# Per-sample diffusion, masked attention pooling, selected linear, adapter and layer normalisation

A Trainium2 kernel in raw Bass, and a series of changes to it. Each change is traced through the code, then its result is given.

Each `program(b, n, q)` call runs the back end of sample `b` beside the front end of sample `n`, and `run` makes these calls for all samples, most of them inside `eng.Fori`. The front end diffuses and scores eight blocks of 128 rows, pools them, and prepares the split weights of the linear layer and the adapter; the back end runs eight tiles through the linear layer, the adapter and the normalisation. For each tile the tensor engine fills one of three `ys` banks, the scalar engine keeps `x3`, the vector engine takes statistics and writes `o_sb`, Pool computes `rstd`, the scalar engine scales, Pool adds `x3`, and a DMA stores the tile. Small rings indexed by the tile number hold the intermediate values. Counting semaphores order every hand-over between engines, with `fin_done` and `stored` given a starting credit for the first pass over the rings.

## The inputs

The reference program's inputs, by name, type and shape:

~~~text
x: float32 [8, 1024, 512]
condB_zX: float32 [8]
condB_zY: float32 [8]
condB_zR: float32 [8]
itok_B_0_2: int32 [8]
itok_B_0_7: int32 [8]
itok_B_0_6: int32 [8]
L1_cond_W1: float32 [512, 128]
L1_cond_b1: float32 [128]
L1_cond_v: float32 [128]
L2_cond_weight: float32 [8, 512, 512]
L2_cond_bias: float32 [8, 512]
L3_cond_down_w: float32 [8, 512, 128]
L3_cond_down_b: float32 [8, 128]
L3_cond_up_w: float32 [8, 128, 512]
L3_cond_up_b: float32 [8, 512]
L3_cond_ln_g: float32 [8, 512]
L3_cond_ln_b: float32 [8, 512]
~~~

## The kernel

This version passes the check below. Parts that the changes do not touch are left out, as marked.

~~~python
from contextlib import ExitStack
import numpy as np
import concourse.bass as bass
from concourse import mybir
F32 = mybir.dt.float32
F32R = mybir.dt.float32r
I32 = mybir.dt.int32
ALU = mybir.AluOpType
ACT = mybir.ActivationFunctionType
AX = mybir.AxisListType
P = 128
BIG = -1.0e30
EPS = 1e-5
TABLE = 7
Z_X, Z_Y, CENTRE, MINUS_R, IS_PREFIX, IS_POSTFIX, IS_CLOZE = range(7)
def wait_past(eng, sem, count):
    if isinstance(count, int) and count <= 0:
        return
    eng.wait_ge(sem, count)
class Chain:
    def __init__(self, sem, per_batch):
        self.sem, self.per_batch, self.n, self.base = sem, per_batch, 0, 0
    def start(self, batch):
        self.n, self.base = 0, batch * self.per_batch
    def mark(self, ins):
        ins.then_inc(self.sem, 1)
        self.n += 1
        return self.n
    def wait(self, eng, n=None):
        eng.wait_ge(self.sem, self.base + (self.n if n is None else n))
    def end(self):
        assert self.n == self.per_batch, (self.n, self.per_batch)
def build(nc, x, condB_zX, condB_zY, condB_zR, itok_B_0_2, itok_B_0_7, itok_B_0_6,
          L1_W1, L1_b1, L1_v, L2_w, L2_b, L3_dw, L3_db, L3_uw, L3_ub, L3_g, L3_b, out):
    B, S, D = x.shape
    A = L1_W1.shape[1]
    NJ = S // P
    KD = D // P
    NC = NJ // 2
    NSUB, NPROF = L2_w.shape[0], L3_dw.shape[0]
    assert A == P and NJ == 8 and KD == 4
    HALF = S // 2
    NB = NJ * NJ
    MASK = P + NB + NJ
    YB, XB, OB = 3, 3, 4
    with ExitStack() as ctx:
        def sb(name, shape, dt=F32):
            return ctx.enter_context(nc.sbuf_tensor(name, shape, dt))
        def ps(name, cols):
            return ctx.enter_context(nc.psum_tensor(name, [P, cols], F32))
        def sem(name):
            return ctx.enter_context(nc.semaphore(name))
        ident = sb("ident", [P, P])
        masks = sb("masks", [P, 3, MASK])
        bias_rows_f = sb("bias_rows_f", [P, P])
        bias_rows_on = sb("bias_rows_on", [P, P], F32R)
        ones = sb("ones", [P, P])
        v_rep = sb("v_rep", [P, P])
        v_col = sb("v_col", [P, 1])
        b1_col = sb("b1_col", [P, 1])
        w1 = sb("w1", [P, KD, A])
        raw3 = sb("raw3", [P, 3, B])
        iota_i = sb("iota_i", [P, NJ], I32)
        tok_i = sb("tok_i", [P, B], I32)
        tok_f = sb("tok_f", [P, B])
        table = sb("table", [P, TABLE, B])
        xn = sb("xn", [P, 2, 2, D + 2])
        xu = sb("xu", [P, 2, 2, D])
        xd = sb("xd", [P, 2, 2, D])
        x1 = sb("x1", [P, NJ, D])
        cur = sb("cur", [P, TABLE])
        mask = sb("mask", [P, MASK])
        pn = sb("pn", [P, S])
        th_pt = sb("th_pt", [P, NJ, P + 1])
# ... lines 75 to 77 left out
        prod = sb("prod", [P, 2, NJ, NJ])
        x2f = sb("x2f", [P, 2, S])
        x1t, x2h, x2l = [], [], []
        for q in range(2):
            with nc.sbuf_tensor(f"x1t{q}", [P, KD, S], F32) as a:
                x1t.append(a)
            x2l.append(sb(f"x2l{q}", [P, KD, S], F32R))
            x2h.append(sb(f"x2h{q}", [P, KD, S], F32R))
        wn = sb("wn", [P, KD, D])
        wth = sb("wth", [P, KD, D], F32R)
        wtl = sb("wtl", [P, KD, D], F32R)
        wd = sb("wd", [P, KD, P])
        vh = sb("vh", [P, KD, P], F32R)
        vl = sb("vl", [P, KD, P], F32R)
        wu = sb("wu", [P, D])
        wuh = sb("wuh", [P, D], F32R)
        wul = sb("wul", [P, D], F32R)
        b_col = sb("b_col", [P, KD])
        bd_col = sb("bd_col", [P, 1])
        bz = sb("bz", [P, 1])
        rows = sb("rows", [P, 3, D])
        bias = sb("bias", [P, 2, D], F32R)
        g_in = sb("g_in", [P, D])
        g_row = sb("g_row", [P, D])
        zf = x2f[:, 0, :]
        zh = sb("zh", [P, S], F32R)
        zl = sb("zl", [P, S], F32R)
        x3 = sb("x3", [P, XB, D])
        o_sb = sb("o_sb", [P, OB, D])
        stats = sb("stats", [P, OB, 6])
        mv = sb("mv", [P, OB, 2])
        ve = sb("ve", [P, OB])
        minus_half = sb("minus_half", [P, 1])
        rstd = sb("rstd", [P, OB])
        carrier = sb("carrier", [P, 1])
        ys = [ps(f"y{i}", D) for i in range(YB)]
        NF = 5
        front_ps = ctx.enter_context(nc.psum_tensor("front_ps", [P, NF, 512], F32))
        pair_a = front_ps[:, 0:2, :].rearrange("p b n -> p (b n)")
        pair_b = front_ps[:, 2:4, :].rearrange("p b n -> p (b n)")
        cbank = front_ps[:, 4, :]
        SN, ZG = cbank[:, 0:NJ], cbank[:, NJ:2 * NJ]
        BZ = pair_a[:, 512:513]
        GROUPS = ((0, 3), (3, 6), (6, 8))
        GROUP_BANK = ((0, 1, 2), (3, 4, 2))
        NG = len(GROUPS)
        off = [0]
        def cols(n):
            off[0] += n
            return small[:, off[0] - n:off[0]]
        MI = cols(NJ)
        MDIAG, MCAR, M, NEGM = cols(NJ), cols(NJ), cols(NJ), cols(NJ)
        KM = cols(NB)
        ARG = cols(2 * NJ + NB)
        EX = cols(2 * NJ + NB)
        E_ROW, KAP, ALH = EX[:, 0:NJ], EX[:, NJ:NJ + NB], EX[:, NJ + NB:]
        ZD, CC, ZT, RZ, AL = cols(NJ), cols((KD + 1) * NJ), cols(NJ), cols(NJ), cols(NJ)
        ZT2 = cols(NJ)
        const_in = sem("const_in")
        const_made = sem("const_made")
        table_made = sem("table_made")
        cur_ready = sem("cur_ready")
        wt_loaded = sem("wt_loaded")
        row_loaded = sem("row_loaded")
        up_loaded = sem("up_loaded")
        halo = sem("halo")
        c_done = sem("c_done")
# ... lines 145 to 166 left out
        p_mm = sem("p_mm")
        x2s = sem("x2s")
        x2h_ready = sem("x2h_ready")
        x2l_ready = sem("x2l_ready")
        wn_ready = sem("wn_ready")
        v_ps = sem("v_ps")
# ... lines 173 to 178 left out
        wtl_ready = sem("wtl_ready")
        wuh_ready = sem("wuh_ready")
        wul_ready = sem("wul_ready")
        row_sum_ready = sem("row_sum_ready")
        bias_h = sem("bias_h")
        bias_ready = sem("bias_ready")
        g_ready = sem("g_ready")
        z_ps = sem("z_ps")
        zf_ready = sem("zf_ready")
# ... lines 188 to 191 left out
        y_free = sem("y_free")
        mv_ready = sem("mv_ready")
        ve_ready = sem("ve_ready")
        rstd_ready = sem("rstd_ready")
        scaled = sem("scaled")
        fin_done = sem("fin_done")
        dve_front = sem("dve_front")
# ... lines 199 to 201 left out
        x_loaded = [sem("x_loaded0"), sem("x_loaded1")]
        stored = [sem(f"stored{i}") for i in range(OB)]
        CREDIT = NJ
        CONST_DMAS, CONST_MADE = 7, 4
        X_DMAS = [6] + [3] * (NC - 2) + [6]
        def x_count(n, c):
            return n * 16 * sum(X_DMAS[c % 2::2]) + 16 * sum(X_DMAS[c % 2:c + 1:2])
        def before(t, ring):
            return t - ring if t >= ring else max(u for u in range(NJ) if u % ring == t % ring) - NJ
        def half(h):
            return slice(h * HALF, (h + 1) * HALF)
        def blk(j):
            return slice(j * P, (j + 1) * P)
        DIFFUSE_AT = ((0, 1), (2,), (3,), (), (), (), (), ())
        def run(eng, program):
            program(None, 0, 0)
            with eng.Fori(0, B - 2, 2) as i:
                program(i, i + 1, 1)
                program(i + 1, i + 2, 0)
            program(B - 2, B - 1, 1)
            program(B - 1, None, 0)
        block = ctx.enter_context(nc.Block())
        @block.sync
        def _(sp):
            def col(a):
                return a.rearrange("(p o) -> p o", o=1)
            def spread(a):
                return a.rearrange("(o b) -> o b", o=1).to_broadcast([P, B])
            def load_constants():
                sp.dma_start(w1[:, :, :], L1_W1.rearrange("(k p) a -> p k a", p=P)).then_inc(const_in, 16)
                sp.dma_start(b1_col[:, :], col(L1_b1)).then_inc(const_in, 16)
                sp.dma_start(v_col[:, :], col(L1_v)).then_inc(const_in, 16)
                for q, z in enumerate((condB_zX, condB_zY, condB_zR)):
                    sp.dma_start(raw3[:, q, :], spread(z)).then_inc(const_in, 16)
                sp.dma_start(tok_i[:, :], spread(itok_B_0_2)).then_inc(const_in, 16)
# ... lines 237 to 239 left out
                def get(dst, lo, hi):
                    src = x[bass.ds(n, 1), lo:hi, :]
                    if hi - lo == size:
                        src = src.rearrange("b (j p) d -> p (b j) d", p=P)
                    else:
                        src = src.rearrange("b p d -> p (b d)")
                    sp.dma_start(dst, src).then_inc(x_loaded[sl], 16)
# ... lines 247 to 262 left out
            def token(tok, n, count):
                return sp.value_load(tok.rearrange("(o b) -> o b", o=1)[:, bass.ds(n, 1)],
                                     min_val=0, max_val=count - 1)
            def load_weights(n):
# ... lines 267 to 280 left out
                for q, (a, i) in enumerate(((L2_b, subject), (L3_b, profile), (L3_ub, profile))):
                    sp.dma_start(rows[:, q, :], a[bass.ds(i, 1), :].to_broadcast([P, D])
                                 ).then_inc(row_loaded, 16)
                wait_past(sp, wul_ready, n)
                wait_past(sp, g_ready, n)
                sp.dma_start(wu[:, :], L3_uw[bass.ds(profile, 1), :, :].rearrange("s p h -> p (s h)")
                             ).then_inc(up_loaded, 16)
                sp.dma_start(g_in[:, :], L3_g[bass.ds(profile, 1), :].to_broadcast([P, D])
                             ).then_inc(up_loaded, 16)
            def front(n):
                load_x(n, 0)
                load_x(n, 1)
                load_weights(n)
                load_x(n, 2)
                load_x(n, 3)
# ... lines 296 to 300 left out
        def _(pool):
            own = [0]
            def link(ins):
                own[0] += 1
                ins.then_inc(pool_own, 1)
                pool.wait_ge(pool_own, own[0])
            def constants():
# ... lines 308 to 321 left out
                link(pool.tensor_copy(count[0], iota_i[:, :]))
                link(pool.tensor_scalar(count[1], count[0], -1.0, float(S + 1), ALU.mult, ALU.add))
                pool.memset(count[2], float(S - 1)).then_inc(const_made, 1)
                link(pool.memset(ones[:, :], 1.0))
# ... lines 326 to 329 left out
                pool.wait_ge(const_in, 16 * CONST_DMAS)
                pool.tensor_scalar(v_rep[:, :], ones[:, :], v_col[:, 0:1], 0.0, ALU.mult,
                                   ALU.add).then_inc(const_made, 2)
            def neighbours(n, c):
                sl = c % 2
                pool.wait_ge(x_loaded[sl], x_count(n, c))
                pool.tensor_tensor(xu[:, sl, :, :], xu[:, sl, :, :], xd[:, sl, :, :],
                                   ALU.add).then_inc(pool_b, 1)
                pool.wait_ge(halo, NC * n + c + 1)
                pool.wait_ge(pool_b, NC * n + c + 1)
                pool.tensor_tensor(xd[:, sl, :, :], xn[:, sl, :, 0:D], xn[:, sl, :, 2:D + 2],
                                   ALU.add).then_inc(pool_a, 1)
            def sum_rows(n):
                pool.wait_ge(row_loaded, 48 * n + 48)
                pool.tensor_tensor(rows[:, 0, :], rows[:, 0, :], rows[:, 1, :],
                                   ALU.add).then_inc(row_sum_ready, 1)
                pool.tensor_tensor(rows[:, 2, :], rows[:, 2, :], rows[:, 1, :],
                                   ALU.subtract).then_inc(row_sum_ready, 1)
            def bias_rest(n):
                pool.wait_ge(wul_ready, n + 1)
                pool.wait_ge(x2l_ready, KD * n + KD)
                wait_past(pool, fin_done, NJ * n + CREDIT)
                pool.wait_ge(row_sum_ready, 2 * n + 2)
                pool.wait_ge(bias_h, n + 1)
                rest = bias[64:P, :, :]
                pool.tensor_tensor(rest, rows[64:P, 0:3:2, :], rest.bitcast(F32),
                                   ALU.subtract).then_inc(bias_ready, 1)
                pool.wait_ge(bias_ready, n + 1)
            def root(b, t):
                r = t % OB
                pool.wait_ge(ve_ready, NJ * b + t + 1)
                pool.tensor_tensor(rstd[:, r:r + 1], ve[:, r:r + 1], minus_half[:, :],
                                   ALU.pow).then_inc(rstd_ready, 1)
            def finish(b, t):
                o = o_sb[:, t % OB, :]
                pool.wait_ge(scaled, NJ * b + t + 1)
                pool.wait_ge(x3_ready, NJ * b + t + 1)
                pool.tensor_tensor(o, o, x3[:, t % XB, :], ALU.add).then_inc(fin_done, 1)
            def rest_up(n):
                pool.wait_ge(wuh_ready, n + 1)
                pool.tensor_tensor(wul[:, :], wu[:, :], wuh[:, :].bitcast(F32),
                                   ALU.subtract).then_inc(wul_ready, 1)
            def rest_x2(n, q, k):
                pool.wait_ge(x2h_ready, KD * n + k + 1)
                pool.wait_ge(x2s, NG * (KD * n + k + 1))
                pool.tensor_tensor(x2l[q][:, k, :], x2f[:, k % 2, :], x2h[q][:, k, :].bitcast(F32),
                                   ALU.subtract).then_inc(x2l_ready, 1)
            def program(b, n, q):
                for t in range(NJ):
                    if n is not None:
                        for c in DIFFUSE_AT[t]:
                            neighbours(n, c)
                    if n is not None and t == 3:
                        sum_rows(n)
                    if n is not None and t == 7:
                        for k in range(3):
                            rest_x2(n, q, k)
                    if b is not None and t >= 1:
                        root(b, t - 1)
                        finish(b, t - 1)
                if n is not None:
                    rest_x2(n, q, 3)
                if b is not None:
                    root(b, NJ - 1)
                    finish(b, NJ - 1)
                if n is not None:
                    rest_up(n)
                    bias_rest(n)
            constants()
            run(pool, program)
        @block.tensor
        def _(pe):
            mm = pe.matmul
            def split_product(dst, parts, first, last):
                for q, (lhs, rhs) in enumerate(parts):
                    ins = mm(dst, lhs, rhs, start=first and q == 0, stop=last and q == len(parts) - 1,
                             skip_group_check=True)
                return ins
            def transpose_x1(n, c):
                pe.wait_ge(l0_done, NC * n + c + 1)
                wait_past(pe, *((wtl_ready, 2 * n), (wtl_ready, 2 * n), (x1t_ready, NC * n + 1),
                                (x1t_ready, NC * n + 2))[c])
                pair = (pair_a, pair_b)[c % 2]
                for k in range(KD):
                    for j in range(2):
                        ins = pe.transpose(pair[:, k * 2 * P + j * P:k * 2 * P + (j + 1) * P],
                                           x1[:, 2 * c + j, blk(k)], ident[:, :])
                ins.then_inc(xt_ps, 1)
            def score_hidden(n, q):
                pe.wait_ge(x1t_ready, NC * n + NC)
                for h in range(2):
                    for k in range(KD):
                        ins = mm(pair_a[:, half(h)], w1[:, k, :], x1t[q][:, k, half(h)],
                                 start=k == 0, stop=k == KD - 1)
                    ins.then_inc(h_ps, 1)
            def scores(n):
                for h in range(2):
                    pe.wait_ge(th_ready, 2 * n + h + 1)
                    mm(pair_b[:, half(h)], v_rep[:, :], th[:, half(h)], start=True, stop=True
                       ).then_inc(sc_ps, 1)
                wait_past(pe, x2s, KD * NG * n)
                for j in range(NJ):
                    ins = mm(SN[:, j:j + 1], th[:, blk(j)], v_col[:, :], start=True, stop=True)
                ins.then_inc(sn_ps, 1)
            def down_through_w(n):
                pe.wait_ge(wn_ready, n + 1)
                pe.wait_ge(th_ready, 2 * n + 2)
                for hb in range(KD):
                    for ob in range(KD):
                        ins = mm(pair_a[:, blk(hb)], wn[:, ob, blk(hb)], wd[:, ob, :],
                                 start=ob == 0, stop=ob == KD - 1)
                ins.then_inc(v_ps, 1)
                for ob in range(KD):
                    ins = mm(BZ, wd[:, ob, :], b_col[:, ob:ob + 1], start=ob == 0, stop=ob == KD - 1)
                ins.then_inc(bz_ps, 1)
            def block_sums(n):
                pe.wait_ge(ex_ready, n + 1)
                mm(ZG, ones[:, :], E_ROW, start=True, stop=True).then_inc(g_ps, 1)
            def transpose_w(n, q):
                pe.wait_ge(*((x2s, KD * NG * (n + 1)), (zf_ready, 4 * n + 4))[q])
                pair = (pair_b, pair_a)[q]
                for hb in (2 * q, 2 * q + 1):
                    for ob in range(KD):
                        o = (hb % 2) * D + ob * P
                        ins = pe.transpose(pair[:, o:o + P], wn[:, ob, blk(hb)], ident[:, :])
                ins.then_inc(wt_ps, 1)
            def transpose_p(n):
                pe.wait_ge(pn_ready, n + 1)
                pe.wait_ge(vl_ready, n + 1)
                pe.wait_ge(bz_ready, n + 1)
                for j in range(NJ):
                    ins = pe.transpose(pair_a[:, blk(j)], pn[:, blk(j)], ident[:, :])
                ins.then_inc(pt_ps, 1)
            def transpose_alpha(n):
                pe.wait_ge(al_ready, n + 1)
                pe.wait_ge(sb_read, n + 1)
                for j in range(NJ):
                    ins = pe.transpose(pair_b[:, blk(j)], AL[:, j:j + 1].to_broadcast([P, P]), ident[:, :])
                ins.then_inc(al_ps, 1)
            def pool_own_block(n, k):
                for g, (j0, j1) in enumerate(GROUPS):
                    last = [u for u in range(NG * k + g)
                            if GROUP_BANK[u // NG % 2][u % NG] == GROUP_BANK[k % 2][g]]
                    if last:
                        pe.wait_ge(x2s, KD * NG * n + last[-1] + 1)
                    else:
                        pe.wait_ge(*((pt_ready, n + 1) if k == 0 and g < 2 else (alb_ready, n + 1)))
# ... lines 477 to 481 left out
            def adapter_down(n, q):
                pe.wait_ge(x2s, KD * NG * n + 2 * NG + 2)
                pe.wait_ge(vl_ready, n + 1)
                for h in range(2):
                    for k in range(KD):
                        if h == 0:
                            pe.wait_ge(x2l_ready, KD * n + k + 1)
                        ins = split_product(pair_a[:, half(h)], (
                            (vh[:, k, :], x2h[q][:, k, half(h)]), (vl[:, k, :], x2h[q][:, k, half(h)]),
                            (vh[:, k, :], x2l[q][:, k, half(h)])), k == 0, k == KD - 1)
                    ins.then_inc(z_ps, 1)
            def linear(b, q, t):
                y = ys[t % YB]
                if t == 0:
                    pe.wait_ge(bias_ready, b + 1)
                pe.wait_ge(y_free, NJ * b + before(t, YB) + 1 + CREDIT)
                mm(y[:, :], bias_rows_on[:, :], bias[:, 0, :], start=True, stop=False, skip_group_check=True)
                for k in range(KD):
                    if t == 0 and k % 2 == 0:
                        pe.wait_ge(wtl_ready, 2 * b + k // 2 + 1)
                    ins = split_product(y[:, :], (
                        (x2h[q][:, k, blk(t)], wth[:, k, :]), (x2h[q][:, k, blk(t)], wtl[:, k, :]),
                        (x2l[q][:, k, blk(t)], wth[:, k, :])), False, k == KD - 1)
                ins.then_inc(y_ps, 1)
            def adapter_up(b, t):
                y = ys[t % YB]
                pe.wait_ge(x3_ready, NJ * b + t + 1)
                if t == 0:
                    pe.wait_ge(wul_ready, b + 1)
                if t % (NJ // 2) == 0:
                    pe.wait_ge(zl_ready, 2 * b + t // (NJ // 2) + 1)
                mm(y[:, :], bias_rows_on[:, :], bias[:, 1, :], start=False, stop=False, skip_group_check=True)
                ins = split_product(y[:, :], ((zh[:, blk(t)], wuh[:, :]), (zh[:, blk(t)], wul[:, :]),
                                              (zl[:, blk(t)], wuh[:, :])), False, True)
                ins.then_inc(u_ps, 1)
            def program(b, n, q):
# ... lines 518 to 555 left out
        def _(act):
            def copy(dst, src):
                return act.activation(dst, src, ACT.Identity)
            def centre(n, c):
                sl = c % 2
                act.wait_ge(x_loaded[sl], x_count(n, c))
                copy(xn[:, sl, :, 0:D + 2:D + 1], xn[:, sl, :, 2:D:D - 3]).then_inc(halo, 1)
                act.wait_ge(cur_ready, n + 1)
                wait_past(act, p_mm, KD * n)
                act.activation(x1[:, 2 * c:2 * c + 2, :], xn[:, sl, :, 1:D + 1], ACT.Identity,
                               bias=cur[:, CENTRE:CENTRE + 1], scale=cur[:, MINUS_R:MINUS_R + 1]
                               ).then_inc(c_done, 1)
            def keep_x1t(n, q, c):
                act.wait_ge(xt_ps, NC * n + c + 1)
                wait_past(act, y_ps, NJ * (n - 1))
                pair = (pair_a, pair_b)[c % 2]
                copy(x1t[q][:, :, c * 2 * P:(c + 1) * 2 * P],
                     pair[:, :].rearrange("p (k q) -> p k q", k=KD)).then_inc(x1t_ready, 1)
            def hidden(n):
                wait_past(act, p_mm, KD * n)
                for h in range(2):
                    act.wait_ge(h_ps, 2 * n + h + 1)
                    act.activation(th[:, half(h)], pair_a[:, half(h)], ACT.Tanh,
                                   bias=b1_col[:, 0:1]).then_inc(th_ready, 1)
            def exps(n):
                act.wait_ge(arg_ready, n + 1)
                wait_past(act, g_ps, n)
                act.activation(EX, ARG, ACT.Exp).then_inc(ex_ready, 1)
                act.wait_ge(negm_ready, n + 1)
                for j in range(NJ):
                    ins = act.activation(pn[:, blk(j)], pn[:, blk(j)], ACT.Exp, bias=NEGM[:, j:j + 1],
                                         accum_out=ZD[:, j:j + 1])
                ins.then_inc(p_exp, 1)
            def round_v(n):
                act.wait_ge(v_ps, n + 1)
                wait_past(act, z_ps, 2 * n)
                copy(vh[:, :, :], pair_a[:, 0:KD * P].rearrange("p (k q) -> p k q", k=KD)
                     ).then_inc(vh_ready, 1)
            def round_w(n, q):
                act.wait_ge(wt_ps, 2 * n + q + 1)
                wait_past(act, y_ps, NJ * n)
                copy(wth[:, 2 * q:2 * q + 2, :], (pair_b, pair_a)[q].rearrange(
                    "p (k q) -> p k q", k=2)).then_inc(wth_ready, 1)
            def round_up(n):
                act.wait_ge(up_loaded, 32 * n + 32)
                wait_past(act, u_ps, NJ * n)
                copy(wuh[:, :], wu[:, :]).then_inc(wuh_ready, 1)
                act.wait_ge(fin_done, NJ * n + CREDIT)
                copy(g_row[:, :], g_in[:, :]).then_inc(g_ready, 1)
                act.wait_ge(row_sum_ready, 2 * n + 2)
                copy(bias[:, :, :], rows[:, 0:3:2, :]).then_inc(bias_h, 1)
            def keep_p(n):
                act.wait_ge(pt_ps, n + 1)
                copy(pt[:, :, P], E_ROW)
                copy(pt[:, :, 0:P], pair_a.rearrange("p (j l) -> p j l", l=P)).then_inc(pt_ready, 1)
                act.wait_ge(al_ps, n + 1)
                wait_past(act, x2s, KD * NG * n)
                copy(alb[:, :], pair_b[:, :]).then_inc(alb_ready, 1)
            def round_x2(n, q, k):
                act.wait_ge(x2s, NG * (KD * n + k + 1))
                copy(x2h[q][:, k, :], x2f[:, k % 2, :]).then_inc(x2h_ready, 1)
            def adapter_relu(n):
                act.wait_ge(bz_ready, n + 1)
                for h in range(2):
                    act.wait_ge(z_ps, 2 * n + h + 1)
                    act.activation(zf[:, half(h)], pair_a[:, half(h)], ACT.Relu,
                                   bias=bz[:, 0:1]).then_inc(zf_ready, 1)
                    act.activation(zh[:, half(h)], pair_a[:, half(h)], ACT.Relu,
                                   bias=bz[:, 0:1]).then_inc(zf_ready, 1)
            def keep_x3(b, t):
                act.wait_ge(y_ps, NJ * b + t + 1)
                act.wait_ge(fin_done, NJ * b + before(t, XB) + 1 + CREDIT)
                copy(x3[:, t % XB, :], ys[t % YB][:, :]).then_inc(x3_ready, 1)
            def scale(b, t):
                o = o_sb[:, t % OB, :]
                act.wait_ge(rstd_ready, NJ * b + t + 1)
                act.wait_ge(y_free, NJ * b + t + 1 + CREDIT)
                act.activation(o, o, ACT.Identity, scale=rstd[:, t % OB:t % OB + 1]).then_inc(scaled, 1)
            def store(b, t):
                act.wait_ge(fin_done, NJ * b + t + 1 + CREDIT)
                act.dma_start(out[bass.ds(b, 1), blk(t), :].rearrange("b p d -> p (b d)"),
                              o_sb[:, t % OB, :]).then_inc(stored[t % OB], 16)
            def program(b, n, q):
                for t in range(NJ):
                    if n is not None:
                        for c in DIFFUSE_AT[t]:
                            centre(n, c)
                    if b is not None:
                        keep_x3(b, t)
                        if t >= 2:
                            scale(b, t - 2)
                        if t >= 4:
                            store(b, t - 4)
                    if n is not None:
                        if t == 1:
                            keep_x1t(n, q, 0)
                            keep_x1t(n, q, 1)
                        if t == 2:
                            keep_x1t(n, q, 2)
                        if t == 3:
                            keep_x1t(n, q, 3)
                            hidden(n)
                        if t == 4:
                            round_v(n)
                            exps(n)
                        if t == 6:
                            keep_p(n)
# ... lines 663 to 667 left out
                if b is not None:
                    scale(b, NJ - 2)
                    store(b, NJ - 4)
                if n is not None:
                    round_w(n, 0)
                if b is not None:
                    scale(b, NJ - 1)
                    store(b, NJ - 3)
                    store(b, NJ - 2)
# ... lines 677 to 683 left out
            run(act, program)
            for q in range(OB):
                act.wait_ge(stored[q], 16 * (B * NJ // OB) + 16)
        @block.vector
        def _(dve):
            front = Chain(dve_front, 24 + NC * 2)
            back = Chain(dve_back, NJ)
            def by_j(a):
                return a.rearrange("p (a b) -> p a b", b=NJ)
            def make_table():
                made = [0]
                def link(ins):
                    made[0] += 1
                    ins.then_inc(dve_setup, 1)
                    dve.wait_ge(dve_setup, made[0])
# ... lines 699 to 705 left out
                centre, cloze = table[:, CENTRE, :], table[:, IS_CLOZE, :]
                link(dve.tensor_scalar(centre, zx, -2.0, 1.0, ALU.mult, ALU.add))
                link(dve.scalar_tensor_tensor(out=centre, in0=zy, scalar=-2.0, in1=centre,
                                              op0=ALU.mult, op1=ALU.add))
                link(dve.tensor_tensor(centre, centre, zr, ALU.add))
                link(dve.tensor_scalar(cloze, table[:, IS_PREFIX, :], -1.0, 1.0, ALU.mult, ALU.add))
                link(dve.tensor_tensor(cloze, cloze, table[:, IS_POSTFIX, :], ALU.subtract))
                dve.wait_ge(const_made, CONST_MADE)
                dve.tensor_copy(bias_rows_on[:, :], bias_rows_f[:, :]).then_inc(table_made, 1)
            def take_scalars(n):
# ... lines 716 to 722 left out
                for kind, col in ((1, IS_POSTFIX), (0, IS_PREFIX)):
                    front.wait(dve)
                    front.mark(dve.scalar_tensor_tensor(
                        out=mask[:, :], in0=masks[:, kind, :], scalar=cur[:, col:col + 1],
                        in1=mask[:, :], op0=ALU.mult, op1=ALU.add))
            def diffuse(n, c):
                sl = c % 2
# ... lines 730 to 735 left out
                front.mark(dve.scalar_tensor_tensor(out=o, in0=xd[:, sl, :, :], scalar=cur[:, Z_X:Z_X + 1],
                                                    in1=o, op0=ALU.mult, op1=ALU.add))
                front.wait(dve)
                dve.scalar_tensor_tensor(out=o, in0=xu[:, sl, :, :], scalar=cur[:, Z_Y:Z_Y + 1],
                                         in1=o, op0=ALU.mult, op1=ALU.add).then_inc(l0_done, 1)
            def add_identity(n):
                dve.wait_ge(wt_loaded, 64 * n + 64)
                diagonal = wn[:, :, :].rearrange("p k h -> p (k h)")
                for k in range(KD):
                    d = diagonal[:, k * (D + P):k * (D + P) + P]
                    ins = dve.tensor_tensor(d, d, ident[:, :], ALU.add)
                ins.then_inc(wn_ready, 1)
            def maxima(n):
                wait_past(dve, pt_ps, n)
                own_mask = mask[:, 0:P].rearrange("p (o l) -> p o l", o=1).to_broadcast([P, NJ // 2, P])
                for h in range(2):
                    dve.wait_ge(sc_ps, 2 * n + h + 1)
                    front.mark(dve.tensor_tensor(pn[:, half(h)].rearrange("p (j l) -> p j l", l=P),
                                                 pair_b[:, half(h)].rearrange("p (j l) -> p j l", l=P),
                                                 own_mask, ALU.add))
                for h in range(2):
                    ins = dve.tensor_reduce(MI[:, 4 * h:4 * h + 4],
# ... lines 758 to 764 left out
                mi_all = MI.rearrange("p (o i) -> p o i", o=1).to_broadcast([P, NJ, NJ])
                front.mark(dve.tensor_tensor(by_j(KM), by_j(mask[:, P:P + NB]), mi_all, ALU.add))
                front.wait(dve)
                front.mark(dve.tensor_reduce(MCAR, by_j(KM), AX.X, ALU.max))
# ... lines 769 to 773 left out
                dve.wait_ge(sn_ps, n + 1)
                front.mark(dve.tensor_tensor(ARG[:, 0:NJ], SN, MI, ALU.subtract))
                mcar_all = MCAR.rearrange("p (j o) -> p j o", o=1).to_broadcast([P, NJ, NJ])
                front.mark(dve.tensor_tensor(by_j(ARG[:, NJ:NJ + NB]), by_j(KM), mcar_all, ALU.subtract))
                dve.tensor_tensor(ARG[:, NJ + NB:], MCAR, M, ALU.subtract).then_inc(arg_ready, 1)
            def rest_v(n):
                dve.wait_ge(vh_ready, n + 1)
                dve.tensor_tensor(vl[:, :, :], pair_a[:, 0:KD * P].rearrange("p (k q) -> p k q", k=KD),
                                  vh[:, :, :].bitcast(F32), ALU.subtract).then_inc(vl_ready, 1)
            def probabilities(n):
                dve.wait_ge(g_ps, n + 1)
                dve.wait_ge(ex_ready, n + 1)
                front.mark(dve.tensor_tensor(prod[:, 0, :, :], ZG.rearrange("p (o i) -> p o i", o=1
                                             ).to_broadcast([P, NJ, NJ]), by_j(KAP), ALU.mult))
                front.wait(dve)
                dve.tensor_reduce(CC[:, 0:NJ], prod[:, 0, :, :], AX.X, ALU.add).then_inc(cc_ready, 1)
                dve.wait_ge(cc_ready, n + 1)
                front.mark(dve.tensor_tensor(ZT, ALH, CC[:, 0:NJ], ALU.mult))
                dve.wait_ge(p_exp, n + 1)
                front.wait(dve)
                front.mark(dve.tensor_tensor(ZT2, ZT, ZD, ALU.add))
                front.wait(dve)
                front.mark(dve.tensor_tensor(ZT, ZT2, mask[:, P + NB:MASK], ALU.mult))
                front.wait(dve)
                front.mark(dve.reciprocal(RZ, ZT))
                front.wait(dve)
                wait_past(dve, al_ps, n)
                dve.tensor_tensor(AL, ALH, RZ, ALU.mult).then_inc(al_ready, 1)
                for j in range(NJ):
                    ins = dve.scalar_tensor_tensor(out=pn[:, blk(j)], in0=pn[:, blk(j)],
                                                   scalar=RZ[:, j:j + 1], in1=ident[:, :],
                                                   op0=ALU.mult, op1=ALU.add)
                ins.then_inc(pn_ready, 1)
            def adapter_bias(n):
                dve.wait_ge(bz_ps, n + 1)
                wait_past(dve, zf_ready, 4 * n)
                dve.tensor_tensor(bz[:, :], BZ, bd_col[:, :], ALU.add).then_inc(bz_ready, 1)
            def rest_w(n, q):
                dve.wait_ge(wth_ready, 2 * n + q + 1)
                dve.tensor_tensor(wtl[:, 2 * q:2 * q + 2, :], (pair_b, pair_a)[q].rearrange(
                    "p (k q) -> p k q", k=2), wth[:, 2 * q:2 * q + 2, :].bitcast(F32),
                    ALU.subtract).then_inc(wtl_ready, 1)
            def carry_terms(n, k):
                dve.wait_ge(p_mm, KD * n + k + 1)
                for g, (j0, j1) in enumerate(GROUPS):
                    sums = front_ps[:, GROUP_BANK[k % 2][g], 0:(j1 - j0) * (P + 1)].rearrange(
                        "p (o i c) -> p o i c", o=1, c=P + 1)[:, :, :, P]
                    ins = dve.tensor_tensor(prod[:, k % 2, :, j0:j1], sums.to_broadcast([P, NJ, j1 - j0]),
                                            by_j(KAP)[:, :, j0:j1], ALU.mult)
                front.mark(ins)
            def add_carry(n, k):
                front.wait(dve)
                carry = CC[:, (k + 1) * NJ:(k + 2) * NJ]
                front.mark(dve.tensor_reduce(carry, prod[:, k % 2, :, :], AX.X, ALU.add))
                wait_past(dve, x2h_ready, KD * n + k - 1)
                wait_past(dve, x2l_ready, KD * n + k - 1)
                if k == 0:
                    dve.wait_ge(alb_ready, n + 1)
                    wait_past(dve, zl_ready, 2 * n)
                front.wait(dve)
                for g, (j0, j1) in enumerate(GROUPS):
                    for j in range(j0, j1):
                        o = (j - j0) * (P + 1)
                        ins = dve.scalar_tensor_tensor(
                            out=x2f[:, k % 2, blk(j)], in0=alb[:, blk(j)], scalar=carry[:, j:j + 1],
                            in1=front_ps[:, GROUP_BANK[k % 2][g], o:o + P], op0=ALU.mult, op1=ALU.add)
                    ins.then_inc(x2s, 1)
            def rest_z(n):
                for h in range(2):
                    dve.wait_ge(zf_ready, 4 * n + 2 * h + 2)
                    dve.tensor_tensor(zl[:, half(h)], zf[:, half(h)], zh[:, half(h)].bitcast(F32),
                                      ALU.subtract).then_inc(zl_ready, 1)
            def normalise(b, t):
                y, r = ys[t % YB], t % OB
                if t == 0:
                    back.start(b)
                dve.wait_ge(u_ps, NJ * b + t + 1)
                back.mark(dve.bn_stats(stats[:, r, :], y[:, :]))
                back.wait(dve)
                dve.memset(carrier[:, :], 0.0)
                dve.bn_aggr(mv[:, r, :], stats[:, r, :]).then_inc(mv_ready, 1)
                dve.wait_ge(mv_ready, NJ * b + t + 1)
                dve.wait_ge(stored[t % OB], 16 * (NJ // OB * b + t // OB) + 16)
                dve.tensor_scalar(ve[:, r:r + 1], mv[:, r, 1:2], EPS, None, ALU.add).then_inc(ve_ready, 1)
                dve.wait_ge(g_ready, b + 1)
                dve.scalar_tensor_tensor(out=o_sb[:, t % OB, :], in0=y[:, :], scalar=mv[:, r, 0:1],
                                         in1=g_row[:, :], op0=ALU.subtract, op1=ALU.mult
                                         ).then_inc(y_free, 1)
            def program(b, n, q):
                for t in range(NJ):
                    if n is not None:
                        if t == 0:
                            take_scalars(n)
                        for c in DIFFUSE_AT[t]:
                            diffuse(n, c)
                        if t == 3:
                            add_identity(n)
                        if t == 4:
                            maxima(n)
                            rest_v(n)
                            adapter_bias(n)
                        if t == 5:
                            probabilities(n)
                        if t == 6:
                            carry_terms(n, 0)
                            add_carry(n, 0)
                            carry_terms(n, 1)
                            add_carry(n, 1)
                        if t == 7:
                            carry_terms(n, 2)
                            add_carry(n, 2)
                            carry_terms(n, 3)
                            add_carry(n, 3)
                    if b is not None and t >= 1:
                        normalise(b, t - 1)
# ... lines 889 to 897 left out
            dve.sem_inc(fin_done, CREDIT)
            for slot in range(OB):
                dve.sem_inc(stored[slot], 16)
            make_table()
            run(dve, program)
_INS = ["x", "condB_zX", "condB_zY", "condB_zR", "itok_B_0_2", "itok_B_0_7", "itok_B_0_6",
        "L1_cond_W1", "L1_cond_b1", "L1_cond_v", "L2_cond_weight", "L2_cond_bias", "L3_cond_down_w",
        "L3_cond_down_b", "L3_cond_up_w", "L3_cond_up_b", "L3_cond_ln_g", "L3_cond_ln_b"]
def kernel(**inputs):
# ... lines 907 to 910 left out
    for name in _INS:
        a = np.ascontiguousarray(inputs[name])
        arrays[f"in_{name}"] = a
        args.append(nc.dram_tensor(f"in_{name}", a.shape, mybir.dt.from_np(a.dtype),
                                   kind="ExternalInput").ap())
    out = nc.dram_tensor("out_0", inputs["x"].shape, F32, kind="ExternalOutput").ap()
# ... lines 917 to 919 left out
~~~

## The check

Each version is built for the chip and then run in the instruction-level simulator with its race detector on. The run must end, and the outputs must be finite and agree with the reference within bounds. A version can fail by a data race (a PSUM bank conflict among them), a semaphore race, a deadlock, NaN or inf, wrong values, a read of memory that it has not written, or a refusal by the build. The simulator fills memory that was never written with NaN and refuses most reads of bytes that still belong to an earlier tile.

## Change 1, to the kernel above

~~~diff
--- before.py
+++ after.py
@@ -42,7 +42,7 @@
     HALF = S // 2
     NB = NJ * NJ
     MASK = P + NB + NJ
-    YB, XB, OB = 3, 3, 4
+    YB, XB, TB, OB = 3, 3, 2, 4
     with ExitStack() as ctx:
         def sb(name, shape, dt=F32):
             return ctx.enter_context(nc.sbuf_tensor(name, shape, dt))
@@ -104,11 +104,11 @@
         zl = sb("zl", [P, S], F32R)
         x3 = sb("x3", [P, XB, D])
         o_sb = sb("o_sb", [P, OB, D])
-        stats = sb("stats", [P, OB, 6])
-        mv = sb("mv", [P, OB, 2])
-        ve = sb("ve", [P, OB])
+        stats = sb("stats", [P, TB, 6])
+        mv = sb("mv", [P, TB, 2])
+        ve = sb("ve", [P, TB])
         minus_half = sb("minus_half", [P, 1])
-        rstd = sb("rstd", [P, OB])
+        rstd = sb("rstd", [P, TB])
         carrier = sb("carrier", [P, 1])
         ys = [ps(f"y{i}", D) for i in range(YB)]
         NF = 5
@@ -356,7 +356,10 @@
                                    ALU.subtract).then_inc(bias_ready, 1)
                 pool.wait_ge(bias_ready, n + 1)
             def root(b, t):
-                r = t % OB
+                r = t % TB
+                pool.wait_ge(mv_ready, NJ * b + t + 1)
+                pool.tensor_scalar(ve[:, r:r + 1], mv[:, r, 1:2], EPS, None, ALU.add
+                                   ).then_inc(ve_ready, 1)
                 pool.wait_ge(ve_ready, NJ * b + t + 1)
                 pool.tensor_tensor(rstd[:, r:r + 1], ve[:, r:r + 1], minus_half[:, :],
                                    ALU.pow).then_inc(rstd_ready, 1)
@@ -630,7 +633,7 @@
                 o = o_sb[:, t % OB, :]
                 act.wait_ge(rstd_ready, NJ * b + t + 1)
                 act.wait_ge(y_free, NJ * b + t + 1 + CREDIT)
-                act.activation(o, o, ACT.Identity, scale=rstd[:, t % OB:t % OB + 1]).then_inc(scaled, 1)
+                act.activation(o, o, ACT.Identity, scale=rstd[:, t % TB:t % TB + 1]).then_inc(scaled, 1)
             def store(b, t):
                 act.wait_ge(fin_done, NJ * b + t + 1 + CREDIT)
                 act.dma_start(out[bass.ds(b, 1), blk(t), :].rearrange("b p d -> p (b d)"),
@@ -844,7 +847,7 @@
                     dve.tensor_tensor(zl[:, half(h)], zf[:, half(h)], zh[:, half(h)].bitcast(F32),
                                       ALU.subtract).then_inc(zl_ready, 1)
             def normalise(b, t):
-                y, r = ys[t % YB], t % OB
+                y, r = ys[t % YB], t % TB
                 if t == 0:
                     back.start(b)
                 dve.wait_ge(u_ps, NJ * b + t + 1)
@@ -853,9 +856,8 @@
                 dve.memset(carrier[:, :], 0.0)
                 dve.bn_aggr(mv[:, r, :], stats[:, r, :]).then_inc(mv_ready, 1)
                 dve.wait_ge(mv_ready, NJ * b + t + 1)
+                dve.wait_ge(g_ready, b + 1)
                 dve.wait_ge(stored[t % OB], 16 * (NJ // OB * b + t // OB) + 16)
-                dve.tensor_scalar(ve[:, r:r + 1], mv[:, r, 1:2], EPS, None, ALU.add).then_inc(ve_ready, 1)
-                dve.wait_ge(g_ready, b + 1)
                 dve.scalar_tensor_tensor(out=o_sb[:, t % OB, :], in0=y[:, :], scalar=mv[:, r, 0:1],
                                          in1=g_row[:, :], op0=ALU.subtract, op1=ALU.mult
                                          ).then_inc(y_free, 1)
~~~

The change cuts `stats`, `mv`, `ve` and `rstd` from four slots to two, moves the `EPS` add from `normalise` to `root`, and puts the `g_ready` wait before the `stored` wait. Two things are to be checked: whether `root` has read an `mv` slot before `bn_aggr` writes it two tiles later, and whether `scale` has read an `rstd` slot before `root` rewrites it.

`root(b, t)` on Pool waits `mv_ready` and reads `mv[:, r, 1:2]` with `r = t % TB`; `bn_aggr` of tile t + 2 writes the same slot. Take tiles 0 and 2 of the last call, `program(B - 1, None, 0)`. With `n` None, the vector engine's loop runs only `normalise`. Before that `bn_aggr` it has waited for `u_ps`, and for `g_ready` and `stored` counts that follow the previous batch's tiles.

`u_ps` of tile 2 follows `x3_ready`, and `keep_x3` waits `fin_done` for `before(2, XB)` = 5 - 8 = -3, tile 5 of the previous batch. At tile 0, `linear` waits `bias_ready`, which reaches Pool's `bias_rest(B - 1)`. The next Pool instruction is the read of `mv` in `root(B - 1, 0)`, and these waits stop one instruction short of it.

For `rstd`, `finish(b, t)` waits `scaled` before Pool comes to `root(b, t + 2)`, so `scale` has read the slot. The `mv` slot is a data race: a late Pool would take tile 2's variance for tile 0.

Verdict: it fails with a data race.

Result: the version failed with a data race.

~~~text
RaceCondition: Single-core race (core 0)
WRITE(mv) without proper synchronization with prior op READ(mv) which is Pool instruction #321, but this WRITE is only synchronized with Pool instructions through #320.
Prior Instruction I-816 :  PL TensorScalarPtr wait:S[mv_ready]>=57 out=[dt.float32@ve_set:[[2, 128], [1, 1]]] in=[dt.float32@mv_set+1:[[4, 128], [1, 1]], 0.00001] op0=AluOpType.add reverse0=False op1=AluOpType.bypass reverse1=False apply_transpose=False is_tensor_scalar_addr=False is_scalar_tensor_tensor=False is_tensor_tensor_scan=False negate_second_output=False  update:S[ve_ready]++1
Current Instruction I-4454 : DVE BNStatsAggregate out=[dt.float32@mv_set:[[4, 128], [1, 2]]] in=[dt.float32@stats_set:[[12, 128], [1, 6]]]  update:S[mv_ready]++1
~~~

## Change 2, to the kernel above

This one passes the check and is taken as given; later changes start from it.

~~~diff
--- before.py
+++ after.py
@@ -42,7 +42,7 @@
     HALF = S // 2
     NB = NJ * NJ
     MASK = P + NB + NJ
-    YB, XB, OB = 3, 3, 4
+    YB, XB, TB, OB = 3, 3, 2, 4
     with ExitStack() as ctx:
         def sb(name, shape, dt=F32):
             return ctx.enter_context(nc.sbuf_tensor(name, shape, dt))
~~~

## Change 3, on top of change 2

~~~diff
--- before.py
+++ after.py
@@ -104,11 +104,11 @@
         zl = sb("zl", [P, S], F32R)
         x3 = sb("x3", [P, XB, D])
         o_sb = sb("o_sb", [P, OB, D])
-        stats = sb("stats", [P, OB, 6])
-        mv = sb("mv", [P, OB, 2])
-        ve = sb("ve", [P, OB])
+        stats = sb("stats", [P, TB, 6])
+        mv = sb("mv", [P, TB, 2])
+        ve = sb("ve", [P, TB])
         minus_half = sb("minus_half", [P, 1])
-        rstd = sb("rstd", [P, OB])
+        rstd = sb("rstd", [P, TB])
         carrier = sb("carrier", [P, 1])
         ys = [ps(f"y{i}", D) for i in range(YB)]
         NF = 5
@@ -356,7 +356,10 @@
                                    ALU.subtract).then_inc(bias_ready, 1)
                 pool.wait_ge(bias_ready, n + 1)
             def root(b, t):
-                r = t % OB
+                r = t % TB
+                pool.wait_ge(mv_ready, NJ * b + t + 1)
+                pool.tensor_scalar(ve[:, r:r + 1], mv[:, r, 1:2], EPS, None, ALU.add
+                                   ).then_inc(ve_ready, 1)
                 pool.wait_ge(ve_ready, NJ * b + t + 1)
                 pool.tensor_tensor(rstd[:, r:r + 1], ve[:, r:r + 1], minus_half[:, :],
                                    ALU.pow).then_inc(rstd_ready, 1)
@@ -630,7 +633,7 @@
                 o = o_sb[:, t % OB, :]
                 act.wait_ge(rstd_ready, NJ * b + t + 1)
                 act.wait_ge(y_free, NJ * b + t + 1 + CREDIT)
-                act.activation(o, o, ACT.Identity, scale=rstd[:, t % OB:t % OB + 1]).then_inc(scaled, 1)
+                act.activation(o, o, ACT.Identity, scale=rstd[:, t % TB:t % TB + 1]).then_inc(scaled, 1)
             def store(b, t):
                 act.wait_ge(fin_done, NJ * b + t + 1 + CREDIT)
                 act.dma_start(out[bass.ds(b, 1), blk(t), :].rearrange("b p d -> p (b d)"),
@@ -844,7 +847,7 @@
                     dve.tensor_tensor(zl[:, half(h)], zf[:, half(h)], zh[:, half(h)].bitcast(F32),
                                       ALU.subtract).then_inc(zl_ready, 1)
             def normalise(b, t):
-                y, r = ys[t % YB], t % OB
+                y, r = ys[t % YB], t % TB
                 if t == 0:
                     back.start(b)
                 dve.wait_ge(u_ps, NJ * b + t + 1)
~~~

The change gives `stats`, `mv`, `ve` and `rstd` two slots and adds to `root` an `EPS` add into `ve` that increments `ve_ready`, leaving the rest of `normalise` as printed. Two things are to be checked: whether the increments of `ve_ready` match the per-tile count that `root` waits for, and whether accesses to each `ve` slot by `normalise` and `root` are ordered.

Each tile now adds 2 to `ve_ready`, one from `pool.tensor_scalar` in `root` and one from `dve.tensor_scalar` in `normalise`. `root` still waits for `NJ * b + t + 1`. At the first tile the wait for 1 passes on either increment, and t complete tiles leave the count at 2t. The count no longer tells whose write has landed.

Both adds write `ve[:, r:r + 1]` with `r = t % TB`. At the first tile the wait in front of Pool's add is for `mv_ready` to reach 1. The vector engine's add waits for the same count and for `stored[0]` to reach 16, which `dve.sem_inc(stored[slot], 16)` supplied at the start. Neither waits for the other, so two engines write slot 0 of `ve` with no order between them.

Values are exposed too: in the last call the vector engine's add for tile 2 waits for the store of the previous batch's tile 6 and, through `u_ps`, the finish of that batch's tile 5, so it can precede the `pow` of tile 0. Pool's `mv` read has a similar gap against `bn_aggr`, but only once a slot is reused; the `ve` writes collide on the first tile.

Verdict: it fails with a data race.

Result: the version failed with a data race.

~~~text
RaceCondition: Single-core race (core 0)
WRITE(ve) without proper synchronization with prior op WRITE(ve) which is Pool instruction #47, but this WRITE is only synchronized with Pool instructions through #46.
Prior Instruction I-435 :  PL TensorScalarPtr wait:S[mv_ready]>=R[Pool_tmp_432] out=[dt.float32@ve_set:[[2, 128], [1, 1]]] in=[dt.float32@mv_set+1:[[4, 128], [1, 1]], 0.00001] op0=AluOpType.add reverse0=False op1=AluOpType.bypass reverse1=False apply_transpose=False is_tensor_scalar_addr=False is_scalar_tensor_tensor=False is_tensor_tensor_scan=False negate_second_output=False  update:S[ve_ready]++1
[cut]
~~~

## Change 4, on top of change 2

~~~diff
--- before.py
+++ after.py
@@ -356,7 +356,10 @@
                                    ALU.subtract).then_inc(bias_ready, 1)
                 pool.wait_ge(bias_ready, n + 1)
             def root(b, t):
-                r = t % OB
+                r = t % TB
+                pool.wait_ge(mv_ready, NJ * b + t + 1)
+                pool.tensor_scalar(ve[:, r:r + 1], mv[:, r, 1:2], EPS, None, ALU.add
+                                   ).then_inc(ve_ready, 1)
                 pool.wait_ge(ve_ready, NJ * b + t + 1)
                 pool.tensor_tensor(rstd[:, r:r + 1], ve[:, r:r + 1], minus_half[:, :],
                                    ALU.pow).then_inc(rstd_ready, 1)
@@ -630,7 +633,7 @@
                 o = o_sb[:, t % OB, :]
                 act.wait_ge(rstd_ready, NJ * b + t + 1)
                 act.wait_ge(y_free, NJ * b + t + 1 + CREDIT)
-                act.activation(o, o, ACT.Identity, scale=rstd[:, t % OB:t % OB + 1]).then_inc(scaled, 1)
+                act.activation(o, o, ACT.Identity, scale=rstd[:, t % TB:t % TB + 1]).then_inc(scaled, 1)
             def store(b, t):
                 act.wait_ge(fin_done, NJ * b + t + 1 + CREDIT)
                 act.dma_start(out[bass.ds(b, 1), blk(t), :].rearrange("b p d -> p (b d)"),
@@ -844,7 +847,7 @@
                     dve.tensor_tensor(zl[:, half(h)], zf[:, half(h)], zh[:, half(h)].bitcast(F32),
                                       ALU.subtract).then_inc(zl_ready, 1)
             def normalise(b, t):
-                y, r = ys[t % YB], t % OB
+                y, r = ys[t % YB], t % TB
                 if t == 0:
                     back.start(b)
                 dve.wait_ge(u_ps, NJ * b + t + 1)
@@ -853,9 +856,8 @@
                 dve.memset(carrier[:, :], 0.0)
                 dve.bn_aggr(mv[:, r, :], stats[:, r, :]).then_inc(mv_ready, 1)
                 dve.wait_ge(mv_ready, NJ * b + t + 1)
+                dve.wait_ge(g_ready, b + 1)
                 dve.wait_ge(stored[t % OB], 16 * (NJ // OB * b + t // OB) + 16)
-                dve.tensor_scalar(ve[:, r:r + 1], mv[:, r, 1:2], EPS, None, ALU.add).then_inc(ve_ready, 1)
-                dve.wait_ge(g_ready, b + 1)
                 dve.scalar_tensor_tensor(out=o_sb[:, t % OB, :], in0=y[:, :], scalar=mv[:, r, 0:1],
                                          in1=g_row[:, :], op0=ALU.subtract, op1=ALU.mult
                                          ).then_inc(y_free, 1)
~~~

The change indexes `stats`, `mv`, `ve` and `rstd` by `t % TB` while their allocations keep `OB` slots, moves the `EPS` add from `normalise` to `root`, and swaps two waits. Two things are to be checked: whether `scale` has read an `rstd` slot before `root` rewrites it, and whether `root` has read an `mv` slot before `bn_aggr` writes it two tiles later.

`rstd[:, r:r + 1]` is written by `root` with `r = t % TB`, so tiles t and t + 2 share a column. Between those two writes Pool passes `finish(b, t)`, which waits `scaled` for `NJ * b + t + 1`. That increment sits on the activation in `scale` that reads the column, so the read is complete before `root(b, t + 2)` is issued.

`mv` still has four slots allocated, but the index `t % TB` touches only 0 and 1. `root` on Pool reads `mv[:, r, 1:2]`, and `bn_aggr` two tiles on replaces it. In `program(B - 1, None, 0)` the vector engine's loop runs `normalise` alone. Ahead of `bn_aggr` for tile 2 its waits lead to `fin_done` of tile 5 of the batch before, since `before(2, XB)` = -3, to `stored` of that batch, and through `linear` of tile 0 to `bias_ready`.

Pool issues `bias_rest(B - 1)` and then the `EPS` add of `root(B - 1, 0)`. The waits cover the first and not the second. The `mv` write of tile 2 is unordered with tile 0's read: a data race.

Verdict: it fails with a data race.

Result: the version failed with a data race.

~~~text
RaceCondition: Single-core race (core 0)
WRITE(mv) without proper synchronization with prior op READ(mv) which is Pool instruction #321, but this WRITE is only synchronized with Pool instructions through #320.
Prior Instruction I-816 :  PL TensorScalarPtr wait:S[mv_ready]>=57 out=[dt.float32@ve_set:[[4, 128], [1, 1]]] in=[dt.float32@mv_set+1:[[8, 128], [1, 1]], 0.00001] op0=AluOpType.add reverse0=False op1=AluOpType.bypass reverse1=False apply_transpose=False is_tensor_scalar_addr=False is_scalar_tensor_tensor=False is_tensor_tensor_scan=False negate_second_output=False  update:S[ve_ready]++1
Current Instruction I-4454 : DVE BNStatsAggregate out=[dt.float32@mv_set:[[8, 128], [1, 2]]] in=[dt.float32@stats_set:[[24, 128], [1, 6]]]  update:S[mv_ready]++1
~~~

## Change 5, on top of change 2

~~~diff
--- before.py
+++ after.py
@@ -356,7 +356,7 @@
                                    ALU.subtract).then_inc(bias_ready, 1)
                 pool.wait_ge(bias_ready, n + 1)
             def root(b, t):
-                r = t % OB
+                r = t % TB
                 pool.wait_ge(ve_ready, NJ * b + t + 1)
                 pool.tensor_tensor(rstd[:, r:r + 1], ve[:, r:r + 1], minus_half[:, :],
                                    ALU.pow).then_inc(rstd_ready, 1)
@@ -630,7 +630,7 @@
                 o = o_sb[:, t % OB, :]
                 act.wait_ge(rstd_ready, NJ * b + t + 1)
                 act.wait_ge(y_free, NJ * b + t + 1 + CREDIT)
-                act.activation(o, o, ACT.Identity, scale=rstd[:, t % OB:t % OB + 1]).then_inc(scaled, 1)
+                act.activation(o, o, ACT.Identity, scale=rstd[:, t % TB:t % TB + 1]).then_inc(scaled, 1)
             def store(b, t):
                 act.wait_ge(fin_done, NJ * b + t + 1 + CREDIT)
                 act.dma_start(out[bass.ds(b, 1), blk(t), :].rearrange("b p d -> p (b d)"),
@@ -844,7 +844,7 @@
                     dve.tensor_tensor(zl[:, half(h)], zf[:, half(h)], zh[:, half(h)].bitcast(F32),
                                       ALU.subtract).then_inc(zl_ready, 1)
             def normalise(b, t):
-                y, r = ys[t % YB], t % OB
+                y, r = ys[t % YB], t % TB
                 if t == 0:
                     back.start(b)
                 dve.wait_ge(u_ps, NJ * b + t + 1)
@@ -853,9 +853,9 @@
                 dve.memset(carrier[:, :], 0.0)
                 dve.bn_aggr(mv[:, r, :], stats[:, r, :]).then_inc(mv_ready, 1)
                 dve.wait_ge(mv_ready, NJ * b + t + 1)
-                dve.wait_ge(stored[t % OB], 16 * (NJ // OB * b + t // OB) + 16)
                 dve.tensor_scalar(ve[:, r:r + 1], mv[:, r, 1:2], EPS, None, ALU.add).then_inc(ve_ready, 1)
                 dve.wait_ge(g_ready, b + 1)
+                dve.wait_ge(stored[t % OB], 16 * (NJ // OB * b + t // OB) + 16)
                 dve.scalar_tensor_tensor(out=o_sb[:, t % OB, :], in0=y[:, :], scalar=mv[:, r, 0:1],
                                          in1=g_row[:, :], op0=ALU.subtract, op1=ALU.mult
                                          ).then_inc(y_free, 1)
~~~

The change indexes `stats`, `mv`, `ve` and `rstd` by `t % TB` while their allocations keep `OB` slots, and moves the `stored` wait in `normalise` to just before the `o_sb` write. Two things are to be checked: whether `root` has read a `ve` slot before `normalise` writes it two tiles later, and whether every `o_sb` slot is stored before it is overwritten.

`ve` has four slots allocated, while `t % TB` uses two, so the vector engine's `dve.tensor_scalar` for tile 2 writes the element that Pool's `root` reads for tile 0. In the last call, `program(B - 1, None, 0)`, only `normalise` runs in the vector engine's loop. Tile 2's write stands behind `u_ps` and `mv_ready`. `mv_ready` is the engine's own count.

`u_ps` needs `x3_ready`; `keep_x3` needs `fin_done` for `before(2, XB)` = -3, a tile of the previous batch. The scalar engine issues `keep_x3(b, 2)` before `scale(b, 0)`, so tile 0's `rstd_ready` is not behind it either. Tile 0's `bias_ready` reaches `bias_rest(B - 1)`, and Pool's next instruction is the `pow` that reads `ve`. No wait covers that read.

`o_sb` keeps `t % OB`. Slot `t % OB` has been stored 2b + t // 4 times before tile t of batch b, each adding 16 to the preloaded 16, and `normalise` waits for exactly that sum right before its write. That ring is ordered; the `ve` slot is a data race.

Verdict: it fails with a data race.

Result: the version failed with a data race.

~~~text
RaceCondition: Single-core race (core 0)
WRITE(ve) without proper synchronization with prior op READ(ve) which is Pool instruction #265, but this WRITE is only synchronized with Pool instructions through #264.
Prior Instruction I-768 :  PL TensorTensor wait:S[ve_ready]>=57 out=[dt.float32@rstd_set:[[4, 128], [1, 1]]] in=[dt.float32@ve_set:[[4, 128], [1, 1]], dt.float32@minus_half_set:[[1, 128], [1, 1]]] op=AluOpType.pow  update:S[rstd_ready]++1
Current Instruction I-4418 : DVE TensorScalarPtr wait:S[mv_ready]>=59 out=[dt.float32@ve_set:[[4, 128], [1, 1]]] in=[dt.float32@mv_set+1:[[8, 128], [1, 1]], 0.00001] op0=AluOpType.add reverse0=False op1=AluOpType.bypass reverse1=False apply_transpose=False is_tensor_scalar_addr=False is_scalar_tensor_tensor=False is_tensor_tensor_scan=False negate_second_output=False  update:S[ve_ready]++1
~~~
